# A change to a kernel

A Trainium2 kernel in Tile for eight cores. Each change is traced through the code before it is run; then its result is given, and at the end why.

## The inputs

From the reference program:

~~~python
kernel_name = 'mk_adj_preln_d1_adj_r2_cf4238'
_drawn_inputs = setup_float32
def setup_float32(seed: int=0):
    np.random.seed(seed)
    _w = jnp.asarray
    def _rec_inputs():
        import jax
        import jax.numpy as jnp
        _gk = jax.random.key(0)
        x = -0.0002037 + 1 * jax.random.normal(jax.random.fold_in(_gk, 1), (5000, 128), jnp.float32)
        _a = jax.random.bernoulli(jax.random.fold_in(_gk, 2), 0.0004, (5000, 5000))
        _a = jnp.logical_or(_a, jnp.swapaxes(_a, -1, -2))
        _a = jnp.logical_or(_a, jnp.eye(5000, dtype=bool))
        _af = _a.astype(jnp.float32)
        adj = _af
        return (x, adj)
    x, adj = _rec_inputs()
    def _L0_gnn_setup():
        import jax, jax.numpy as jnp
        import numpy as np
        N = 5000
        F = 128
        C = 16
        AL = 0.1
        EPS = 1e-12
        key = jax.random.key(0)
        k1, k2, k3, k4 = jax.random.split(key, 4)
        A = (jax.random.uniform(k1, (N, N)) > 0.99).astype(jnp.float32)
        x = jax.random.normal(k2, (N, F), dtype=jnp.float32)
        h0 = jax.random.normal(k3, (N, F), dtype=jnp.float32)
        labels = jax.random.randint(k4, (N,), 0, C)
        y = jax.nn.one_hot(labels, C, dtype=jnp.float32)
        return {'input': x, 'A': A, 'h0': h0, 'y': y}
    _L0_gnn_all = _L0_gnn_setup()
    _L0_gnn_in = {k: v for k, v in _L0_gnn_all.items() if k in ('h0', 'y')}
    del _L0_gnn_all
    return {'x': x, 'adj': adj, 'L0_gnn_h0': _L0_gnn_in['h0'], 'L0_gnn_y': _L0_gnn_in['y']}
def setup_float32(seed=0):
    import zlib
    import numpy as np
    out = dict(_drawn_inputs(seed))
    spreads = {}
    factors = {}
    for name, (base, spread) in spreads.items():
        noise = np.random.default_rng([zlib.crc32(name.encode()), seed]).standard_normal(out[name].shape)
        drawn = base * np.exp(spread * noise) if base else spread * noise
        out[name] = jnp.asarray(drawn.astype(out[name].dtype))
    for name, factor in factors.items():
        out[name] = (out[name] * factor).astype(out[name].dtype)
    return out
def setup_inputs():
    return {k: jnp.asarray(v).astype(jnp.bfloat16) for k, v in setup_float32(0).items()}
~~~

## The kernel

This version passes the check below.

~~~python
import concourse.bass as bass
import concourse.tile as tile
from concourse import mybir
from concourse.masks import make_identity
from concourse.replica_groups import (
    get_dma_mask_from_physical,
    logical_to_physical_core_id,
)
from concourse.libnrt import PhysicalAddress
BF = mybir.dt.bfloat16
F32 = mybir.dt.float32
U16 = mybir.dt.uint16
ALU = mybir.AluOpType
ACTF = mybir.ActivationFunctionType
ENG = mybir.EngineType
NC = 8
R = 625
B = 125
NB = 5
T = 40
F = 128
N = 5000
AL = 0.1
EPS_L1 = 1e-12
EPS_LN = 1e-5
SHARD = ("core_a", "core_b", "hbm")
GROUPS = ([0, 1], [2, 3], [4])
STEPS = (
    [(0, 0, 8), (0, 8, 8), (1, 0, 8), (1, 8, 8)]
    + [(0, 16, 8), (0, 24, 8), (0, 32, 8)]
    + [(1, 16, 8), (1, 24, 8), (1, 32, 8)]
    + [(2, 0, 16), (2, 16, 16), (2, 32, 8)]
)
CHUNKS = ((0, 4, 0, 256), (4, 4, 0, 256), (0, 3, 250, 375), (3, 3, 250, 375), (6, 2, 250, 375))
FOLD = (0, 1, 2, 3, 4, 5, 7, 8)
HA = 2
def input_shard_spec():
    return {
        "x": (SHARD, None),
        "adj": (SHARD, None),
        "L0_gnn_h0": (SHARD, None),
    }
def tile_cols(t):
    if t < 16:
        k, o, step = t // 8, t % 8 // 2 * 256 + t % 2, 2
    else:
        r, q = divmod(t - 16, 3)
        k = 2 + r // 3
        o, step = (r % 3 * 375 + q, 2) if q < 2 else (r % 3 * 375 + 250, 1)
    return k, o, o + 127 * step + 1, step
def kernel(tc, ins, outs):
    nc = tc.nc
    x, adj, h0, y = ins["x"], ins["adj"], ins["L0_gnn_h0"], ins["L0_gnn_y"]
    out = outs[0]
    groups = [list(range(NC))]
    with (
        tc.tile_pool(name="sb", bufs=1) as sb,
        tc.tile_pool(name="gs", bufs=3) as gs,
        tc.tile_pool(name="vs", bufs=9) as vs,
        tc.tile_pool(name="wk", bufs=3) as wk,
        tc.tile_pool(name="psa", bufs=1, space=bass.MemoryType.PSUM) as psa,
        tc.tile_pool(name="psg", bufs=5, space=bass.MemoryType.PSUM) as psg,
        tc.tile_pool(name="pso", bufs=1, space=bass.MemoryType.PSUM) as pso,
        tc.manual_schedule(
            engines={ENG.PE, ENG.DVE, ENG.Activation, ENG.SP, ENG.Pool}
        ),
    ):
        def rows(d, g):
            return d[g * 250 : min(R, (g + 1) * 250)].rearrange("(p b) c -> p b c", p=B)
        def rows01(d):
            return d[0:500].rearrange("(v p e) c -> p v (e c)", v=2, e=2)
        steps = STEPS
        last = len(steps) - 1
        xs = sb.tile([B, NB, F], BF, name="xs")
        nc.sync.dma_start(
            out=xs[:, 0:4].rearrange("p (v e) f -> p v (e f)", v=2), in_=rows01(x)
        )
        nc.scalar.dma_start(out=xs[:, 4:5], in_=rows(x, 2))
        pid = nc.sync.partition_id()
        yn = sb.tile([B, T, 16], BF, name="yn")
        yr = y[:, :].rearrange("(r i) c -> r i c", r=NC)
        nc.scalar.dma_start(
            out=yn[:, 0:16].rearrange("p (r e) c -> p r (e c)", e=2),
            in_=yr[:, 0:250].rearrange("r (p e) c -> p r (e c)", e=2),
        )
        yo = sb.tile([B, NB, 16], BF, name="yo")
        ym = y[bass.ds(pid * R, R), :]
        nc.sync.dma_start(out=yo[:, 0:2], in_=rows(ym, 0))
        y3 = yn[:, 16:T].rearrange("p (r q) c -> p r (q c)", q=3)
        A = [
            [
                [sb.tile([B, n * w + 8], BF, name=f"A{b}_{k}") for k, (_, n, _, w) in enumerate(CHUNKS)]
                for b in bl
            ]
            for bl in GROUPS
        ]
        for ag in A:
            for ab in ag:
                for a, (_, n, _, w) in zip(ab, CHUNKS):
                    nc.gpsimd.memset(a[:, n * w :], 0.0)
        def load_a(g, k):
            r0, n, c0, w = CHUNKS[k]
            for bi, ab in enumerate(A[g]):
                nc.sync.dma_start(
                    out=ab[k][:, 0 : n * w].rearrange("p (r i) -> p r i", i=w),
                    in_=rows(adj, g)[:, bi, :].rearrange("p (r i) -> p r i", i=R)[
                        :, r0 : r0 + n, c0 : c0 + w
                    ],
                )
        load_a(0, 0)
        for g in (1, 2):
            nc.sync.dma_start(out=yo[:, 2 * g : min(NB, 2 * g + 2)], in_=rows(ym, g))
        load_a(0, 1)
        nc.sync.dma_start(
            out=y3[:, :, 0:32],
            in_=yr[:, 250:500].rearrange("r (p e) c -> p r (e c)", e=2),
        )
        ident = sb.tile([128, 128], BF, name="ident")
        make_identity(nc, ident[:])
        epsb = sb.tile([B, 1], F32, name="epsb")
        nc.vector.memset(epsb[:], EPS_LN)
        zero = sb.tile([128, 512], BF, name="zero")
        nc.vector.memset(zero[:], 0.0)
        yz = sb.tile([128, 2, NB, 128], BF, name="yz")
        nc.vector.memset(yz[:], 0.0)
        yop = sb.tile([B, NB, 2, 32], BF, name="yop")
        nc.vector.memset(yop[:], 0.0)
        ones = sb.tile([B, 32], BF, name="ones")
        nc.vector.memset(ones[:], 1.0)
        sel = sb.tile([128, 1], BF, name="sel")
        nc.vector.memset(sel[:], 1.0 / 32.0)
        P = psa.tile([128, 2, 1024], BF, name="P")
        nc.vector.memset(P[:, 1].bitcast(F32), 0.0)
        sd = sb.tile([B, NB], F32, name="sd")
        nc.scalar.activation(sd[:, 0:1], epsb[:], ACTF.Sqrt)
        early = pso.tile([128, 1024], BF, name="acc")
        def warm(k, out=P[:, 0]):
            for _ in range(k):
                nc.tensor.matmul(
                    out.bitcast(F32),
                    lhsT=zero[:, 0:128],
                    rhs=zero[:],
                    start=True,
                    stop=True,
                )
        yT = sb.tile([128, 5, B], BF, name="yT")
        yf = yn[:].rearrange("p t c -> p (t c)")
        def make_yt(m0, m1, pt, copy):
            for m in range(m0, m1):
                nc.tensor.transpose(
                    pt[:, (m - m0) * 128 : (m - m0) * 128 + B],
                    yf[:, 128 * m : 128 * m + 128],
                    ident[:B, :B],
                )
            copy(
                yT[:, m0:m1],
                pt[:, 0 : (m1 - m0) * 128].rearrange("p (u w) -> p u w", w=128)[
                    :, :, 0:B
                ],
            )
        def pad_yo(b0, b1):
            for e in range(2):
                nc.gpsimd.tensor_copy(
                    yop[:, b0:b1, e, 16 * e : 16 * e + 16], yo[:, b0:b1]
                )
        def make_yz(b0, b1, copy, pt):
            for e in range(2):
                for b in range(b0, b1):
                    for k in range(4):
                        s = e * (b1 - b0) + b - b0
                        nc.tensor.matmul(
                            pt[32 * k : 32 * k + 32, s * 128 : s * 128 + B],
                            lhsT=yop[:, b, e, :],
                            rhs=ident[:B, :B],
                            is_transpose=True,
                            start=True,
                            stop=True,
                            tile_position=(0, 32 * k),
                        )
            return lambda: copy(
                yz[:, :, b0:b1, 0:B],
                pt[:, 0 : 2 * (b1 - b0) * 128].rearrange(
                    "p (e b w) -> p e b w", e=2, w=128
                )[:, :, :, 0:B],
            )
        own = [sb.tile([B, len(bl), F], BF, name=f"own{g}") for g, bl in enumerate(GROUPS)]
        recv = [
            sb.tile([B, NC, len(bl), F], BF, name=f"recv{g}")
            for g, bl in enumerate(GROUPS[:2])
        ]
        recv.append(nc.dram_tensor("recv2", [NC, B, F], BF))
        xh = sb.tile([B, NB, F], F32, name="xh")
        M = [
            sb.tile([B, T, len(bl), 128], BF, name=f"M{g}") for g, bl in enumerate(GROUPS)
        ]
        acc = [pso.tile([128, 512], F32, name="acc")] * 2
        ac0 = (0, 256, 0)
        Gs = {}
        Vs = {}
        def stage_g(c, dve=()):
            g, t0, nt = steps[c]
            bl = GROUPS[g]
            n = len(bl)
            w = n * 128
            G = gs.tile([B, nt, w], BF, name="G")
            Gs[c] = G
            gp = [psg.tile([B, 512], F32, name="g") for _ in range(4)]
            for mm in range(nt // 8):
                for e in range(2):
                    for k in range(4):
                        i = 2 * mm + e
                        nc.tensor.matmul(
                            gp[k][:, i * w : (i + 1) * w],
                            lhsT=yT[32 * k : 32 * k + 32, t0 // 8 + mm, :],
                            rhs=yz[32 * k : 32 * k + 32, e, bl[0] : bl[0] + n, :],
                            start=True,
                            stop=True,
                            tile_position=(32 * k, 0),
                        )
            gv = G[:].rearrange("p (m k e) w -> p k m (e w)", k=4, e=2)
            for k in range(4):
                cp = nc.vector.tensor_copy if k in dve else nc.scalar.copy
                cp(
                    gv[:, k],
                    gp[k][:, 0 : nt // 4 * w].rearrange("p (m ew) -> p m ew", ew=2 * w),
                )
        def stage_t(c, later=False, parts=1, between=None):
            g, t0, nt = steps[c]
            n = len(GROUPS[g])
            for bi in range(n):
                for tt in range(nt):
                    t = t0 + tt
                    k, ca, cb, cs = tile_cols(t)
                    sl = (tt * n + bi) * 64
                    for h in range(2):
                        p0, p1 = (0, 64) if h == 0 else (64, B)
                        nc.tensor.matmul(
                            P[:, h, sl : sl + p1 - p0],
                            lhsT=A[g][bi][k][p0:p1, ca:cb:cs],
                            rhs=ident[p0:p1, p0:p1],
                            is_transpose=True,
                            start=True,
                            stop=True,
                            tile_position=(64 * h, 0),
                        )
            for u in range(parts):
                ta, tb = nt * u // parts, nt * (u + 1) // parts
                if u:
                    between()
                nc.vector.tensor_tensor(
                    M[g][:, t0 + ta : t0 + tb].rearrange("p t b (h w) -> p (t b) h w", h=2),
                    P[:B, :, ta * n * 64 : tb * n * 64].rearrange("p h (s w) -> p s h w", w=64),
                    Gs[c][:, ta:tb].rearrange("p t (b h w) -> p (t b) h w", h=2, w=64),
                    ALU.mult,
                )
            if not later:
                stage_abs(c)
        def stage_abs(c):
            g, t0, nt = steps[c]
            ns = nt * len(GROUPS[g])
            m = M[g][:, t0 : t0 + nt]
            V = vs.tile([B, ns * 128], BF, name="V")
            Vs[c] = V
            nc.vector.tensor_scalar(
                V[:].bitcast(U16),
                m.rearrange("p t b w -> p (t b w)").bitcast(U16),
                0x7FFF,
                None,
                ALU.bitwise_and,
            )
            if folded(c):
                for u in range(4):
                    nc.gpsimd.tensor_tensor(
                        V[:, u * 256 : u * 256 + 256],
                        V[:, u * 256 : u * 256 + 256],
                        V[:, 1024 + u * 256 : 1280 + u * 256],
                        ALU.add,
                    )
        def folded(c):
            return c in FOLD
        def stage_ones(cs):
            n = len(GROUPS[steps[cs[0]][0]])
            w = n * 128
            aS = psg.tile([128, 512], F32, name="g")
            for c in cs:
                nt = steps[c][2] // 2 if folded(c) else steps[c][2]
                for t in range(nt):
                    nc.tensor.matmul(
                        aS[32 * (t % 4) : 32 * (t % 4) + 32, 0:w],
                        lhsT=ones[:],
                        rhs=Vs[c][:, t * w : (t + 1) * w],
                        start=c == cs[0] and t < 4,
                        stop=c == cs[-1] and t >= nt - 4,
                        tile_position=(0, 32 * (t % 4)),
                    )
            S = wk.tile([128, 2, 256], BF, name="S")
            nc.scalar.copy(S[:, 0, 0:w], aS[:, 0:w])
            nc.vector.tensor_tensor(S[:, 1, 0:w], aS[:, 0:w], S[:, 0, 0:w], ALU.subtract)
            return S
        def h_tile(t):
            if t < 16:
                return hall[0][:, t // 2, t % 2 * F : (t % 2 + 1) * F]
            r, q = divmod(t - 16, 3)
            return hall[1][:, r, q * F : (q + 1) * F]
        def stage_main(c):
            g, t0, nt = steps[c]
            n = len(GROUPS[g])
            if g == 2 and t0 == 0:
                acc.append(psg.tile([128, 512], F32, name="g"))
            for t in range(t0, t0 + nt):
                for bi in range(n):
                    a0 = ac0[g] + bi * F
                    nc.tensor.matmul(
                        acc[g][:, a0 : a0 + F],
                        lhsT=M[g][:, t, bi, :],
                        rhs=h_tile(t),
                        start=t == (16 if g == 1 else 0) and bi == 0,
                        stop=t == T - 1 and bi == n - 1,
                    )
        def sums(l1, S):
            for bi in range(2):
                for u in range(2):
                    nc.tensor.matmul(
                        l1[:, bi : bi + 1],
                        lhsT=S[:, u, bi * 128 : bi * 128 + 128],
                        rhs=sel[:],
                        start=u == 0,
                        stop=u == 1,
                    )
        def direct(l1, c):
            _, t0, nt = steps[c]
            for t in range(nt):
                nc.tensor.matmul(
                    l1[:, 0:1],
                    lhsT=Vs[c][:, t * 128 : t * 128 + 128],
                    rhs=ones[:, 0:1],
                    start=t0 + t == 0,
                    stop=t0 + t == T - 1,
                )
        def scales(g, l1, between=None):
            n = len(GROUPS[g])
            r = wk.tile([B, 2], F32, name="r")
            nc.vector.tensor_scalar(
                r[:, 0:n], l1[:B, 0:n], EPS_L1, 1.0 / (1.0 - AL), ALU.max, ALU.mult
            )
            if between:
                between()
            r2 = wk.tile([B, 2], F32, name="r2")
            nc.vector.reciprocal(r2[:, 0:n], r[:, 0:n])
            return r2
        def finish(g, sup, r2, blocks=(0, 1)):
            for bi in blocks:
                b = GROUPS[g][bi]
                nc.vector.scalar_tensor_tensor(
                    own[g][:, bi, :],
                    sup[:B, ac0[g] + bi * F : ac0[g] + bi * F + F],
                    r2[:, bi : bi + 1],
                    xh[:, b, :],
                    ALU.mult,
                    ALU.add,
                )
        def store(g):
            o = out[:, :].rearrange("(r i) f -> r i f", r=NC)[
                :, g * 250 : min(R, g * 250 + 250), :
            ]
            op = o.rearrange("r (p b) f -> p r b f", p=B)
            nc.sync.dma_start(out=op[:, 0], in_=own[g][:])
            if g < 2:
                nc.sync.dma_start(out=op[:, 1:NC], in_=recv[g][:, 1:NC])
            else:
                nc.sync.dma_start(
                    out=o[1:NC].rearrange("r i f -> r (i f)").rearrange("r (k w) -> r k w", k=16),
                    in_=recv[g][1:NC].rearrange("r i f -> r (i f)").rearrange("r (k w) -> r k w", k=16),
                )
        def gather():
            shared = [t[:] for t in recv]
            with tc.collective(
                replica_groups=groups, shared_outs=shared, sems=len(recv)
            ) as cc:
                for arm in tc.SwitchCoreId([ENG.Pool, ENG.SP], n=128):
                    rank = arm.logical % NC
                    root = arm.logical - rank
                    dst = PhysicalAddress.from_phys(logical_to_physical_core_id(root))
                    mask_from = lambda lg: get_dma_mask_from_physical(
                        logical_to_physical_core_id(lg), logical_to_physical_core_id(root)
                    )
                    if rank == 0:
                        cc.wait_entry_barrier(synchronizes=shared)
                        total = sum(
                            bin(mask_from(root + i)).count("1") for i in range(1, NC)
                        )
                        for g, sem in enumerate(cc.sems):
                            cc.wait_inc(sem, total, acquire=[recv[g][:]])
                            store(g)
                    else:
                        for g, sem in enumerate(cc.sems):
                            cc.remote_dma(
                                recv[g][:, rank] if g < 2 else recv[g][rank],
                                own[g][:] if g < 2 else own[g][:, 0],
                                remote_sem=sem,
                                pid=dst.pnc,
                                routing_id=arm.pa.rid,
                                dma_engine_mask=mask_from(arm.logical),
                            )
        hall = [
            sb.tile([B, NC, HA * F], BF, name="hall0"),
            sb.tile([B, NC, (NB - HA) * F], BF, name="hall1"),
        ]
        with tc.collective(
            replica_groups=groups, shared_outs=[h[:] for h in hall], sems=2
        ) as cc:
            st = sb.tile([B, NB, nc.vector.BN_STATS_DIM], F32, name="st")
            mv = sb.tile([B, NB, nc.vector.BN_AGGR_DIM], F32, name="mv")
            for q in range(NB):
                nc.vector.bn_stats(st[:, q, :], xs[:, q, :])
            for q in range(NB):
                nc.vector.bn_aggr(mv[:, q, :], st[:, q, :])
            rstd = sb.tile([B, NB], F32, name="rstd")
            nmr = sb.tile([B, NB], F32, name="nmr")
            nc.scalar.activation(sd[:], mv[:, :, 1], ACTF.Sqrt, bias=epsb[:])
            nc.vector.reciprocal(rstd[:], sd[:])
            nc.vector.scalar_tensor_tensor(
                nmr[:], mv[:, :, 0], -1.0, rstd[:], ALU.mult, ALU.mult
            )
            hl = [
                sb.tile([B, HA * F], BF, name="hl0"),
                sb.tile([B, (NB - HA) * F], BF, name="hl1"),
            ]
            lt = sb.tile([B, 3, F], F32, name="lt")
            def hl_of(q):
                return hl[0][:, q * F : (q + 1) * F] if q < HA else hl[1][:, (q - HA) * F : (q - HA + 1) * F]
            def ln_act(q):
                nc.scalar.activation(
                    hl_of(q),
                    xs[:, q, :],
                    ACTF.Relu,
                    bias=nmr[:, q : q + 1],
                    scale=rstd[:, q : q + 1],
                )
            def ln0(eng, q, i):
                eng.tensor_scalar(
                    lt[:, i], xs[:, q, :], mv[:, q, 0:1], mv[:, q, 0:1], ALU.max, ALU.subtract
                )
            def ln1(eng, q, i):
                eng.tensor_scalar(hl_of(q), lt[:, i], rstd[:, q : q + 1], None, ALU.mult)
            warm(7, early[:])
            make_yt(0, 2, psg.tile([128, 1024], BF, name="g"), nc.scalar.copy)
            pad_yo(0, 2)
            make_yz(0, 2, nc.vector.tensor_copy, early)()
            ln_act(0)
            ln_act(1)
            ln0(nc.vector, 2, 0)
            stage_g(0, dve=(1,))
            stage_t(0, later=True, parts=2, between=lambda: ln1(nc.vector, 2, 0))
            def exchange(i):
                inc = cc.remote_dma_broadcast_einops(
                    hall[i][:], hl[i][:], remote_sem=cc.sems[i], repeat="R p f -> S p R f"
                )
                cc.wait_inc(cc.sems[i], inc, acquire=[hall[i][:]])
            exchange(0)
            pad_yo(2, 5)
            ln0(nc.gpsimd, 3, 1)
            ln1(nc.gpsimd, 3, 1)
            ln0(nc.gpsimd, 4, 2)
            stage_g(1)
            make_yz(2, 5, nc.vector.tensor_copy, early)()
            stage_abs(0)
            stage_t(1)
            ln1(nc.gpsimd, 4, 2)
            exchange(1)
        seen = sb.tile([1, 2, 8], BF, name="seen")
        nc.sync.dma_start(out=seen[:, 0], in_=hl[0][0:1, HA * F - 8 :])
        load_a(1, 0)
        nc.sync.dma_start(
            out=y3[:, :, 32:48], in_=yr[:, 500:R].rearrange("r p c -> p r c")
        )
        load_a(1, 1)
        load_a(0, 2)
        load_a(0, 3)
        nc.sync.dma_start(out=seen[:, 1], in_=hl[1][0:1, (NB - HA) * F - 8 :])
        load_a(0, 4)
        hs = sb.tile([B, NB, F], BF, name="hs")
        nc.sync.dma_start(
            out=hs[:, 0:4].rearrange("p (v e) f -> p v (e f)", v=2), in_=rows01(h0)
        )
        nc.sync.dma_start(out=hs[:, 4:5], in_=rows(h0, 2))
        for k in (2, 3, 4):
            load_a(1, k)
        for k in range(5):
            load_a(2, k)
        stage_g(2)
        stage_main(0)
        def l1_tile():
            return psg.tile([128, 512], F32, name="g")
        for c in range(2, last + 1):
            if c == last:
                l1 = l1_tile()
                direct(l1, 10)
            if c < 8 or c == last:
                stage_t(c)
            if c == 2:
                make_yt(2, 5, psg.tile([128, 1024], BF, name="g"), nc.scalar.copy)
            if c == 8:
                S = stage_ones([0, 1, 4, 5, 6])
            if c < last:
                stage_g(c + 1)
            if c == 9:
                l1 = l1_tile()
                sums(l1, S)
                r2 = scales(0, l1)
            if c == 11:
                l1 = l1_tile()
                sums(l1, S)
                nc.vector.tensor_tensor(sup[:, 256:], sup[:, 256:], acc[1][:, 256:], ALU.add)
                r2 = scales(1, l1)
                finish(1, sup, r2, blocks=(0,))
            if 8 <= c < last:
                stage_t(c)
            if c in (7, 8, 9):
                b = slice(2 * c - 14, min(NB, 2 * c - 12))
                nc.vector.scalar_tensor_tensor(
                    xh[:, b], hs[:, b], AL, xs[:, b], ALU.mult, ALU.add
                )
            if c in (9, 10):
                finish(0, sup, r2, blocks=(c - 9,))
            if c == 11:
                finish(1, sup, r2, blocks=(1,))
            if c == 10:
                S = stage_ones([2, 3, 7, 8, 9])
            stage_main(c - 1)
            if c == 7:
                sup = sb.tile([128, 512], F32, name="sup")
                nc.scalar.copy(sup[:], acc[0][:])
        direct(l1, last - 1)
        direct(l1, last)
        r2 = scales(2, l1)
        stage_main(last)
        finish(2, acc[2], r2, blocks=(0,))
        gather()
~~~

## The check

Each version is built for the chip and then run in the instruction-level simulator with its race detector on. The run must end, and the outputs must be finite and agree with the reference within bounds. A version can fail by a data race, a semaphore race, a deadlock, NaN or inf, wrong values, a read of memory that it has not written, or a refusal by the build. The simulator fills memory that was never written with NaN and refuses most reads of bytes that still belong to an earlier tile. Tile gives a tile its slot at its first write; tiles of one tag take their slots in the order in which the code first writes them, while other ready work may be reordered; a deadlock over slots is found when the kernel is built.

## Change 1, to the kernel above

~~~diff
--- before.py
+++ after.py
@@ -348,10 +348,9 @@
             r2 = wk.tile([B, 2], F32, name="r2")
             nc.vector.reciprocal(r2[:, 0:n], r[:, 0:n])
             return r2
-        def finish(g, sup, r2, blocks=(0, 1)):
-            for bi in blocks:
-                b = GROUPS[g][bi]
-                nc.vector.scalar_tensor_tensor(
+        def finish(g, sup, r2, engines):
+            for bi, (b, eng) in enumerate(zip(GROUPS[g], engines)):
+                eng.scalar_tensor_tensor(
                     own[g][:, bi, :],
                     sup[:B, ac0[g] + bi * F : ac0[g] + bi * F + F],
                     r2[:, bi : bi + 1],
@@ -500,8 +499,6 @@
                 stage_t(c)
             if c == 2:
                 make_yt(2, 5, psg.tile([128, 1024], BF, name="g"), nc.scalar.copy)
-            if c == 8:
-                S = stage_ones([0, 1, 4, 5, 6])
             if c < last:
                 stage_g(c + 1)
             if c == 9:
@@ -511,22 +508,28 @@
             if c == 11:
                 l1 = l1_tile()
                 sums(l1, S)
-                nc.vector.tensor_tensor(sup[:, 256:], sup[:, 256:], acc[1][:, 256:], ALU.add)
-                r2 = scales(1, l1)
-                finish(1, sup, r2, blocks=(0,))
+                r2 = scales(
+                    1,
+                    l1,
+                    lambda: nc.vector.tensor_tensor(
+                        sup[:, 256:], sup[:, 256:], acc[1][:, 256:], ALU.add
+                    ),
+                )
+                finish(1, sup, r2, (nc.vector, nc.gpsimd))
             if 8 <= c < last:
-                stage_t(c)
+                stage_t(c, later=c == 10)
+            if c == 8:
+                S = stage_ones([0, 1, 4, 5, 6])
+            if c == 10:
+                S = stage_ones([2, 3, 7, 8, 9])
+                stage_abs(c)
             if c in (7, 8, 9):
                 b = slice(2 * c - 14, min(NB, 2 * c - 12))
                 nc.vector.scalar_tensor_tensor(
                     xh[:, b], hs[:, b], AL, xs[:, b], ALU.mult, ALU.add
                 )
-            if c in (9, 10):
-                finish(0, sup, r2, blocks=(c - 9,))
-            if c == 11:
-                finish(1, sup, r2, blocks=(1,))
-            if c == 10:
-                S = stage_ones([2, 3, 7, 8, 9])
+            if c == 9:
+                finish(0, sup, r2, (nc.vector, nc.vector))
             stage_main(c - 1)
             if c == 7:
                 sup = sb.tile([128, 512], F32, name="sup")
@@ -535,5 +538,5 @@
         direct(l1, last)
         r2 = scales(2, l1)
         stage_main(last)
-        finish(2, acc[2], r2, blocks=(0,))
+        finish(2, acc[2], r2, (nc.vector,))
         gather()
~~~

### Trace

1. Hunks in order.
   - `finish` takes `engines` and zips them with `GROUPS[g]`; it writes `own[g]` and reads `sup`, `r2`, `xh`.
   - `stage_ones([0, 1, 4, 5, 6])` leaves its place before `stage_g(9)`; tags "g", "V", "S".
   - At c=11 the `sup` add becomes the `between` of `scales`, and `finish(1)` is one call, block 0 on `nc.vector`, block 1 on `nc.gpsimd`.
   - `stage_t(10)` gets `later=True`; both `stage_ones` calls sit after `stage_t`; `stage_abs(10)` follows the second.
   - `finish(0)` runs whole at c=9.
   - `finish(2)` gets `(nc.vector,)`.

2. `finish` indices. For g=0, `zip([0, 1], (vector, vector))` gives bi=0,b=0 and bi=1,b=1. For g=1, bi=0,b=2 on Vector and bi=1,b=3 on Pool. For g=2, `zip([4], (vector,))` gives bi=0,b=4. The column starts are `ac0[g] + bi * F`: 0, 128; 256, 384; 0. These match the old blocks, and no call leaves a block out.

3. Does the Pool instruction touch PSUM? The Trainium skill's PSUM page bars GpSimd from it. For g=1 the operand `sup` is `sb.tile([128, 512], F32, name="sup")`, which is SBUF. `r2` comes from `wk`, `xh` and `own[1]` from `sb`; all are SBUF. The PSUM source `acc[2]` is used only with `nc.vector`. The memory rule is met. All inputs are fp32 starting at partition 0, with a [125,1] scalar and a bf16 SBUF output. The instruction is a multiply and an add, whose arithmetic kinds Pool already runs as `tensor_scalar` and `tensor_tensor`. The skill does not list `scalar_tensor_tensor` for GpSimd either way, so a small doubt about the builder remains.

4. V slots: `bufs=9`, first writes in order of c. V0..V8 take nine slots by c=8. V9 is written in `stage_t(9)` at c=9 and needs V0 free. V0's last reader is the matmul of `stage_ones([0, 1, 4, 5, 6])`, now after `stage_t(8)` but still in c=8. That reader precedes V9 in program order. V10 at c=10 needs V1, read in the same c=8 call. V11 at c=11 can take the slot of V4, read in the same c=8 call. V12 can take that of V5, read there too. Even if the slots go to whichever tile is free, each demand has an earlier release. V4, V5 and V6 are freed at c=8 as well.

5. Was the move of `stage_abs(10)` after `stage_ones` dangerous for V10? Its writer is the Vector AND in `stage_abs(10)`; its first reader is `direct(l1, 10)` at c=12. `folded(10)` is false, so no Pool add touches it. `m` is M[2] columns t=0..15, written by the multiply in `stage_t(10)`, earlier on Vector. `Vs[10]` exists before c=12. `stage_ones` at c=10 reads V2, V3, V7, V8, V9 only, and V9 was made at c=9. No read comes before its write.

6. PSUM tag "g", five slots. First-write order becomes: c=8 four `gp` for step 9, then aS; c=9 four `gp` for step 10, then l1; c=10 four `gp` for step 11, then aS; c=11 four `gp` for step 12, l1, then acc[2]; c=12 l1.
   The fifth tile in c=8 needs one older slot. Earlier `gp` tiles are freed by their Scalar copies in the preceding `stage_g`. At c=9 the four `gp` need slots freed by the copies of step 9 and perhaps aS, which Scalar's `copy(S[:, 0...])` and Vector's subtract release in c=8. At c=10 the l1 of c=9 is freed by the `ALU.max` in `scales(0)`. At c=11 aS of c=10 is freed by its copy and subtract. acc[2] then takes a free slot and holds it; l1 at c=12 takes another after the step 12 copies. Every releasing instruction stands earlier in the engines' listed order than the tile that needs it.

7. Can the engines cycle at c=10? PE: `stage_g(11)`, the transposes of step 10, then ones. Vector: multiply, subtract, AND. Scalar: G copies, then the S copy. The subtract needs ones on PE and the S copy on Scalar; ones needs V9 (Vector, c=9) and the Pool folds of V7 and V8 (issued at c=7 and 8). None needs the AND of step 10 or anything later. The transposes of step 11 need P free, released by the multiply of step 10 ahead of the subtract. No cycle forms. At c=8 the same holds: ones needs V6 and older.

8. The lambda in `scales(1)`. Vector order: `max` on l1, the `sup` add, reciprocal, then the finish on block 0. acc[1] columns 256..511 receive steps 7, 8, 9; `stage_main(9)` is at c=10, so its matmuls precede the add. `sup` was copied at c=7 from the same bank and holds group 1's first sixteen t. The `start` at t == 16 in step 7 comes in `stage_main(7)` at c=8, after that copy. The sum is added once. `stage_main(10)` goes to the separate "g" tile, so the bank is quiet.

9. `r2` and `S` by name. The S of c=8 feeds `sums` at c=9; the S of c=10 feeds `sums` at c=11. `r2` of c=9 is used by `finish(0)` in the same trip, where the old code carried it to c=10. `r2` of c=11 serves both finishes there. `wk` has three buffers per tag, more than the live count.

10. xh: c=7 writes blocks 0,1; c=8 writes 2,3; c=9 writes 4. `finish(0)` at c=9 reads 0,1; `finish(1)` at c=11 reads 2,3; `finish(2)` reads 4. Each is written beforehand.

11. New cross-engine edges: Pool reads the `sup` add, `r2` and `xh` made by Vector. These are ordinary tile accesses, for which Tile emits the waits. Vector writes `own[1][:, 0]` and Pool `own[1][:, 1]`, disjoint bytes. `gather` reads `own[1][:]` in `remote_dma` on Pool and in `store` on SP, so both need the Pool write finished. The skill warns that Pool's issue order is no completion order; the tracked write gives the wait, as with `hl[1]`, which Pool's `ln1` writes ahead of the broadcast. The `sup` tile is not rewritten after c=11, so Pool's read has no later overwriter.

12. Weighing: no slot cycle, no changed sum, no early read. The riskiest new access is Pool's finish of block 1, closed by `sup` being an `sb` tile and by the tracked dependency into `gather`. The residue is whether the builder takes that operation on Pool. The forecast is a pass.

Verdict before the run: it passes the check (chance of passing: 88 in 100).

### Result

The version was refused by the build.

~~~text
ValueError: I-1241: Engine Pool is invalid for TensorScalarPtr instruction. Must be DVE. A scalar_tensor_tensor runs only on the Vector engine (DVE), and the compiler refuses the program. Use nc.vector.scalar_tensor_tensor
~~~

## Trying a fix

The message refuses a scalar_tensor_tensor on Pool: the TensorScalarPtr instruction behind it must run on DVE. The change turned `nc.vector.scalar_tensor_tensor` in `finish` into `eng.scalar_tensor_tensor`. At c == 11, `finish(1, sup, r2, (nc.vector, nc.gpsimd))` pairs bi=1, b=3 with `nc.gpsimd`, so that call sets off the refusal. The calls for groups 0 and 2 name only `nc.vector`, as do the `nmr` and `xh` instructions, so the slip has no second place. Step 3 checked memory and left the builder as a doubt. A repair must keep the fused form on Vector. Moving block 1 back would also do, but would drop the split. Pool already runs its two halves: `tensor_scalar` with a pointer scalar in `ln1`, and `tensor_tensor` with ALU.add in `stage_abs`. These, through fp32 `lt[:, 1]`, keep block 1 there.

~~~diff
--- before.py
+++ after.py
@@ -516,5 +516,11 @@
                     ),
                 )
-                finish(1, sup, r2, (nc.vector, nc.gpsimd))
+                finish(1, sup, r2, (nc.vector,))
+                nc.gpsimd.tensor_scalar(
+                    lt[:, 1], sup[:B, 384:512], r2[:, 1:2], None, ALU.mult
+                )
+                nc.gpsimd.tensor_tensor(
+                    own[1][:, 1, :], lt[:, 1], xh[:, 3, :], ALU.add
+                )
             if 8 <= c < last:
                 stage_t(c, later=c == 10)
~~~

The one-element tuple makes `zip` issue only block 0, on Vector; Pool writes block 1 with two forms of instruction used elsewhere. `lt[:, 1]` was last read by the `ln1` of q=3, long before, and takes no new space. Its fp32 product keeps the arithmetic, and both instructions cover the same 125 partitions. The tracked writes order `gather`. The remaining risks are a fault hidden by the build refusal, such as a slot cycle, and the mixed-dtype Pool add; both seem small. Chance of passing: 88 in 100.

The patched version passed the check.

The pass confirms that Pool takes the two split instructions and the check found no slot, race or value fault in the patched version; the patched version was not run on a chip. The patch cures the fault for the check and keeps block 1 of group 1 on Pool. It gives up the fused form there, at the price of a second instruction through `lt[:, 1]`, and the per-engine `finish` call for that block. No other printed line needs mending.

## Why change 1 failed

The deciding rule comes from the builder's message: a `scalar_tensor_tensor` runs only on the Vector engine, wherever its operands lie, so having `sup`, `r2`, `xh` and `own[1]` all in SBUF could not make the fused form legal on Pool. Before the change, `finish` named `nc.vector` in its body, so no caller could choose another engine.

On a chip. The build refuses this version, so no program exists and nothing reaches a chip.

The trace in hindsight. Step 3 went wrong. It asked about PSUM, found SBUF, and wrote that the instruction "is a multiply and an add, whose arithmetic kinds Pool already runs as `tensor_scalar` and `tensor_tensor`". Legality of those two instructions was carried over to a third. Step 12 kept this only as a residue.

The printed code gave a sign: every `scalar_tensor_tensor` in the passing kernel (`nmr`, `xh`, `finish`) is on `nc.vector`, while the compute instructions that its lines issue on Pool, the helper `make_identity` aside, are only `memset`, `tensor_copy`, `tensor_tensor` and `tensor_scalar`. That was a warning, not a proof; the rule is the builder's, known to someone familiar with it.

Step 4's count holds: V9 needs V0, last read at c=8. Steps 4 to 10 trace moves that the patched version keeps. Step 11's edges on Pool's write of `own[1]` remain there, where the writer is now the `tensor_tensor`.

To carry over. When a change makes the engine of an instruction a parameter, check that very instruction on each engine passed in; similar arithmetic accepted there as `tensor_scalar` or `tensor_tensor` does not show that `scalar_tensor_tensor` is.
